# A change to a kernel

A Trainium2 kernel in raw Bass. Each change is traced through the code before it is run; then its result is given, and at the end why.

## The inputs

From the reference program:

~~~python
kernel_name = 'mk_sandwich_d1_jaxref_r4_e6cff5'
~~~

The reference program's inputs, by name, type and shape:

~~~text
L0_attn_x: float32 [8, 2048, 256]
L0_attn_Wk: float32 [256, 256]
L0_attn_Wq: float32 [256, 256]
L0_attn_Wv: float32 [256, 256]
L0_attn_Wo: float32 [256, 256]
L0_attn_bo: float32 [256]
L0_ffn_W_r: float32 [256, 256]
L0_ffn_W_k: float32 [256, 256]
L0_ffn_W_v: float32 [256, 256]
L0_ffn_mu_r: float32 [256]
L0_ffn_mu_k: float32 [256]
~~~

## The kernel

This version passes the check below. Parts that the changes do not touch are left out, as marked.

~~~python
from contextlib import ExitStack
import concourse.bass as bass
from concourse import mybir
F32 = mybir.dt.float32
F16 = mybir.dt.float16
ALU = mybir.AluOpType
ACT = mybir.ActivationFunctionType
AX = mybir.AxisListType
P = 128
HALF = P // 2
def sandwich(nc, x, Wk, Wq, Wv, Wo, bo, W_r, W_k, W_v, mu_r, mu_k, out):
    B, L, A = x.shape
    H, HS, M, ITERS = 16, 16, 64, 6
    KB = A // P
    HB = H // KB
    PAIRS, PB = H // 2, H // 2 // KB
    CH = 512
    NC, NT = L // CH, CH // P
    DEN = L // M
    TM = P // DEN
    EPS = 1e-5
    QSCALE = HS ** -0.5
    assert HS * HB == P and M == HALF and NC == 4 and NT == 4
    ctx = ExitStack()
    with ctx:
        def sb(name, shape, dt=F32, c=ctx):
            return c.enter_context(nc.sbuf_tensor(name, shape, dt))
        def sem(name):
            return ctx.enter_context(nc.semaphore(name))
        bank = [ctx.enter_context(nc.psum_tensor(f"bank{i}", [P, 512], F32)) for i in range(2)]
# ... lines 31 to 43 stand in the diff
        eye15 = sb("eye15", [P, M], F16)
        eye13 = sb("eye13", [P, M], F16)
        WS = 16.0
        w16 = sb("w16", [P, 3, 2, KB, A], F16)
# ... lines 48 to 52 left out
        mu = sb("mu", [P, 2, KB])
        const_made = sem("const_made")
        weights_in = sem("weights_in")
# ... lines 56 to 64 stand in the diff
        ROWS = range(GR)
        NTL = NC * NT
        wq = sb("wq", [P, KB, A], c=part1)
# ... lines 68 to 84 left out
        X = [sb(f"X{s}", [P, PAIRS, M], c=part1) for s in ROWS]
# ... lines 86 to 134 left out
        part2 = ctx.enter_context(ExitStack())
        block = ctx.enter_context(nc.Block())
        part1.close()
# ... lines 138 to 145 stand in the diff
        q_stack = sb("q_stack", [P, PAIRS, P], F16, c=part2)
# ... lines 147 to 157 stand in the diff
        rr3 = sb("rr3", [P, PAIRS], c=part2)
        un = sb("un", [P, PAIRS, HS], c=part2)
        zt = sb("zt", [P, PAIRS, M], c=part2)
        wbd = sb("wbd", [P, PAIRS, 2, HS], c=part2)
        p1 = sb("p1", [P, PAIRS, CH], c=part2)
        oT = sb("oT", [P, KB, CH], c=part2)
        yy = sb("yy", [P, NT, A], c=part2)
        xres = sb("xres", [P, NT, A], c=part2)
        xm = [sb(f"xm{i}", [P, NT, A], c=part2) for i in range(3)]
# ... lines 167 to 175 left out
        def hold(eng):
            eng.sem_inc(held[eng.engine], 1)
        class Norm:
# ... lines 179 to 201 left out
            def root(self, act, g, c):
# ... lines 203 to 207 left out
                nc.scalar.activation(self.rstd[c % self.copies][:, :], self.ln[:, :], ACT.Exp,
                                     scale=-0.5).then_inc(self.rstd_made, 1)
# ... lines 210 to 220 left out
        setup2 = sem("setup2")
# ... lines 222 to 224 left out
        bank_drained = [sem(f"bank{i}_drained") for i in range(2)]
        wide_full = [sem(f"wide{i}_full") for i in range(2)]
        wide_drained = [sem(f"wide{i}_drained") for i in range(2)]
        acc_full = [sem(f"acc{i}_full") for i in range(2)]
        acc_drained = [sem(f"acc{i}_drained") for i in range(2)]
        x_hi = sem("x_hi")
        q_hi = sem("q_hi")
        k_hi = sem("k_hi")
# ... lines 233 to 246 stand in the diff
        xm_made = sem("xm_made")
        x2h_read = sem("x2h_read")
        carry = sem("carry")
        dx_made = sem("dx_made")
        xr_made = sem("xr_made")
        xk_made = sem("xk_made")
        sg_ln = sem("sg_ln")
        sg_made = sem("sg_made")
# ... lines 255 to 277 stand in the diff
                "V": (1, 0, 0), "D": (1, 0, 0), "E": (0, 2, 0), "H": (1, 0, 1), "O": (1, 0, 0), "N": (0, 0, 0),
                "XA": (0, 0, 0), "OA": (0, 0, 0), "NA": (0, 0, 0), "TA": (0, 0, 0), "GA": (0, 0, 0),
                "GB": (0, 0, 0), "GS": (0, 0, 0), "T": (1, 0, 0), "G1": (1, 0, 1), "G2": (1, 0, 0),
                ("G1", NC - 1): (2, 0, 0)}
        def gate_key_banks(at, c):
            u = at["G1", c]
            if c < NC - 1:
                return acc, acc_full, acc_drained, u.acc
            return bank, bank_full, bank_drained, u.bank + 1
# ... lines 287 to 297 left out
        def part2_program(eng, stage):
            at, _ = uses(PRO, (0, 0, 0))
            for key in PRO:
                if key[0] in stage:
                    stage[key[0]](at, 0, key[1])
            with eng.Fori(0, B - 1) as b:
                base = [p + b * n for p, n in zip(pro_n, body_n)]
                at, _ = uses(BODY, base)
                for key in BODY:
                    if key[0] in stage:
                        stage[key[0]](at, b + 1 if key[0] in NEXT else b, key[1])
            base = [p + (B - 1) * n for p, n in zip(pro_n, body_n)]
            at, _ = uses(LAST, base)
            for key in LAST:
                if key[0] in stage:
                    stage[key[0]](at, B - 1, key[1])
        @block.sync
        def _(sp):
# ... lines 316 to 338 left out
            sp.wait_ge(p_pe, len(pe_steps) * B // GR)
            sp.wait_ge(setup2, 8)
            def load_q(b):
                load_bd(q_bd, False, 0, b, q_bd_in)
                src = lm_dram[bass.ds(b, 1)].rearrange("a p (t w k m) -> p (a t) w k m", t=2, w=2, k=KB)
                for slot, t in enumerate((0, 1, 0)):
                    for h in range(HB):
                        q, j = h // 2, h % 2
                        r = slice(32 * slot + HS * j, 32 * slot + HS * (j + 1))
                        sp.dma_start(q_stack[r, q::PB, j * M:(j + 1) * M],
                                     src[h * HS:(h + 1) * HS, t, 0, :, :]).then_inc(q_stack_in, 16)
            def load_bd(dst, lo, key, b, done):
                n = 2 if lo else 1
                src = lm_dram[bass.ds(b, 1)].rearrange("a p (t w k m) -> p (a t) w k m", t=2, w=2, k=KB)
                for h in range(HB):
# ... lines 354 to 359 stand in the diff
                    hold(sp)
                src = x[bass.ds(b, 1), c * CH:(c + 1) * CH, :].rearrange("a (t p) n -> p (a t) n", p=P)
                sp.dma_start(xin[c % 2][:, :, :], src).then_inc(x_in[c % 2], 16)
            def stage_X(at, b, c):
                if c == 0:
                    if not isinstance(b, int):
                        sp.wait_ge(m3_max, b)
                        hold(sp)
                    load_bd(kA_bd, False, 1, b, kA_bd_in)
                    if isinstance(b, int):
                        load_q(b)
                if isinstance(b, int):
                    load_x(b, c)
# ... lines 373 to 378 stand in the diff
                hold(sp)
                for slot, src in enumerate((kh, kh, kl)):
                    for q in range(PB):
                        sp.dma_start(k_stack[32 * slot:32 * slot + 32, q::PB, c * CH:(c + 1) * CH],
                                     src[32 * q:32 * q + 32, :, :]).then_inc(k_stack_in, 16)
            def stage_F(at, b, c):
# ... lines 385 to 394 stand in the diff
                if not isinstance(b, int):
                    load_x(b + 1, 0)
                    load_x(b + 1, 1)
                    sp.wait_ge(q_bd_free, b + 1)
                    hold(sp)
                    load_q(b + 1)
            def stage_E(at, b, c):
                sp.wait_ge(xm_made, b * NC + c)
                hold(sp)
                src = x[bass.ds(b, 1), c * CH:(c + 1) * CH, :].rearrange("a (t p) n -> p (a t) n", p=P)
                sp.dma_start(xres[:, :, :], src).then_inc(res_in[c % 2], 16)
            def stage_GA(at, b, c):
                sp.wait_ge(fin_made, b * NC + c + 1)
# ... lines 408 to 415 stand in the diff
        def _(pool):
            g = nc.gpsimd
            g.memset(ident[:, :], 0.0).then_inc(const_made, 1)
            g.memset(pool_w[:, :], 1.0 / DEN).then_inc(const_made, 1)
# ... lines 420 to 426 stand in the diff
            o = M - TM
            g.affine_select(out=pool_w[:, :], in_=pool_w[:, :], compare_op=ALU.is_ge, fill=0.0, base=DEN * o,
                            pattern=[[-DEN, 2 * M - TM]], channel_multiplier=1).then_inc(const_made, 1)
            pool.wait_ge(const_made, 8)
            g.affine_select(out=pool_w[:, :], in_=pool_w[:, :], compare_op=ALU.is_ge, fill=0.0,
                            base=DEN - 1 - DEN * o, pattern=[[DEN, 2 * M - TM]],
                            channel_multiplier=-1).then_inc(const_made, 1)
            g.affine_select(out=head_mask[:, :], in_=head_mask[:, :], compare_op=ALU.is_ge, fill=0.0, base=0,
                            pattern=[[-HS, HB]], channel_multiplier=1).then_inc(const_made, 1)
            pool.wait_ge(const_made, 10)
            g.affine_select(out=head_mask[:, :], in_=head_mask[:, :], compare_op=ALU.is_ge, fill=0.0,
                            base=HS - 1, pattern=[[HS, HB]], channel_multiplier=-1).then_inc(const_made, 1)
            op = ones_pair[:, :].rearrange("p (h d) -> p h d", h=2)
            g.affine_select(out=op, in_=op, compare_op=ALU.is_ge, fill=0.0, base=0,
                            pattern=[[-M, 2], [0, HS]], channel_multiplier=1).then_inc(const_made, 1)
# ... lines 442 to 450 stand in the diff
                for t in (XT_bd, ST_bd, ZT_bd):
                    g.memset(t[s][:, :, :, :], 0.0).then_inc(p_zero, 1)
            pool.wait_ge(p_pe, len(pe_steps) * B // GR)
            pool.wait_ge(p_dve, len(dve_steps) * B // GR)
            pool.wait_ge(lm_out, 16 * B)
# ... lines 456 to 470 stand in the diff
                pool.wait_ge(norm_y.applied, n + 1)
                pool.wait_ge(fin_made, b * NC + max(c - 2, 0))
                g.tensor_tensor(xm[c % 3][:, :, :], yy[:, :, :], xres[:, :, :],
                                ALU.add).then_inc(xm_made, 1)
            def stage_T(at, b, c):
                u, n = at["T", c].bank, b * NC + c
                pool.wait_ge(xk_made, n)
                pool.wait_ge(carry, n + 1)
                for k in range(KB):
                    pool.wait_ge(bank_drained[k], u + 1)
                g.tensor_tensor(xkT[:, :, :], x2T[:, :, 1:CH + 1], x2T[:, :, 0:CH],
                                ALU.subtract).then_inc(dx_made, 1)
            def stage_GA(at, b, c):
# ... lines 484 to 488 left out
        def _(act):
            sc = nc.scalar
# ... lines 491 to 498 left out
            with act.Fori(0, B // GR) as i:
# ... lines 500 to 553 left out
                for s in ROWS:
# ... lines 555 to 557 left out
                    act.dma_start(zt_dram[bass.ds(n, 1)].rearrange("a p n -> p (a n)"),
                                  X[s][:, :, :].rearrange("p a m -> p (a m)")).then_inc(zt_out, 16)
            act.wait_ge(p_pe, len(pe_steps) * B // GR)
            act.wait_ge(p_dve, len(dve_steps) * B // GR)
            act.wait_ge(lm_out, 16 * B)
            act.wait_ge(zt_out, 16 * B)
            def stage_X(at, b, c):
                if not (isinstance(b, int) and c < 2):
                    act.wait_ge(norm_x.applied, b * NC + c - 1)
                norm_x.root(act, b * NC + c, c)
            def stage_R(at, b, c):
                u = at["R", c].bank
                for k in range(KB):
# ... lines 571 to 581 stand in the diff
                    sc.activation(kh[:, k, :], acc[k][:, :], ACT.Copy, scale=1.0 / WS).then_inc(k_hi, 1)
                for j in range(2):
                    act.wait_ge(bank_full[j], u + 2)
                    sc.activation(vv[:, c * NT + 2 * j:c * NT + 2 * j + 2, :],
                                  bank[j][:, :].rearrange("p (t n) -> p t n", t=2), ACT.Copy, scale=1.0 / WS)\
                        .then_inc(bank_drained[j], 1)
            def stage_F(at, b, c):
                u = at["F", 0].wide
                for t in range(c * NT, (c + 1) * NT):
                    act.wait_ge(wide_full[t % 2], u + t // 2 + 1)
                    if t >= 2:
                        act.wait_ge(e3_read, b * (NC * NT - 1) + t - 1)
                    sc.activation(e3[t % 2][:, :], wide[t % 2][:, :], ACT.Exp).then_inc(wide_drained[t % 2], 1)
            def stage_W(at, b, c):
                a = at["W", 0].acc
                act.wait_ge(acc_full[0], a + 1)
                sc.activation(uT[:, :], acc[0][:, 0:KB * P], ACT.Copy).then_inc(acc_drained[0], 1)
                act.wait_ge(acc_full[1], a + 1)
                sc.activation(rs3[:, :], acc[1][:, 0:256], ACT.Copy).then_inc(acc_drained[1], 1)
            def stage_V(at, b, c):
                u = at["V", 0].bank
                for j in range(2):
                    r = slice(j * HALF, (j + 1) * HALF)
                    act.wait_ge(bank_full[j], u + 1)
                    act.wait_ge(setup2, 8)
                    sc.activation(wbd[r, :, j, :], bank[j][r, 0:PAIRS * HS].rearrange("p (a d) -> p a d", a=PAIRS),
# ... lines 608 to 625 stand in the diff
                    sc.activation(oT[:, k, :], bank[k][:, :], ACT.Ln).then_inc(bank_drained[k], 1)
                    act.wait_ge(bank_drained[k], u + 1)
                    sc.activation(oT[:, k, :], oT[:, k, :], ACT.Exp, scale=-1.0).then_inc(rc_made, 1)
# ... lines 629 to 632 left out
            def stage_T(at, b, c):
                u, n = at["T", c].bank, b * NC + c
                act.wait_ge(carry, n + 1)
                for k in range(KB):
                    act.wait_ge(bank_full[k], u + 1)
                    sc.activation(x2T[:, k, 1:CH + 1], bank[k][:, :], ACT.Copy).then_inc(bank_drained[k], 1)
            def stage_G1(at, b, c):
# ... lines 640 to 645 left out
                src, full, drained, a = gate_key_banks(at, c)
# ... lines 647 to 649 left out
            def stage_GB(at, b, c):
# ... lines 651 to 655 left out
                for j in range(2):
                    act.wait_ge(bank_drained[j], u + 1)
                sc.activation(sg[:, :, :], sg[:, :, :], ACT.Ln, bias=1.0).then_inc(sg_ln, 1)
                act.wait_ge(sg_ln, n + 1)
                sc.activation(sg[:, :, :], sg[:, :, :], ACT.Exp, scale=-1.0).then_inc(sg_made, 1)
            def stage_GA(at, b, c):
# ... lines 662 to 664 left out
            part2_program(act, {"X": stage_X, "GB": stage_GB, "R": stage_R, "A": stage_A, "V": stage_V,
                                "D": stage_D, "F": stage_F, "W": stage_W, "E": stage_E, "H": stage_H,
                                "OA": stage_OA, "NA": stage_NA, "T": stage_T, "G1": stage_G1, "GA": stage_GA})
        @block.vector
        def _(dve):
            v = nc.vector
            dve.wait_ge(const_made, NCONST)
# ... lines 672 to 677 stand in the diff
                dve.wait_ge(w16_hi, w + 1)
                v.scalar_tensor_tensor(out=w16[:, w, 1, :, :], in0=src[:, :, :], scalar=WS, in1=w16[:, w, 0, :, :],
                                       op0=ALU.mult, op1=ALU.subtract).then_inc(w16_lo, 1)
# ... lines 681 to 683 left out
            with dve.Fori(0, B // GR) as i:
# ... lines 685 to 797 left out
            dve.wait_ge(p_pe, len(pe_steps) * B // GR)
            dve.wait_ge(lm_out, 16 * B)
            dve.wait_ge(zt_out, 16 * B)
            def stage_X(at, b, c):
                dve.wait_ge(x_in[c % 2], 16 * (b * 2 + c // 2 + 1))
                norm_x.stats(dve, xin[c % 2], b * NC + c, c)
            def stage_XA(at, b, c):
                if not (isinstance(b, int) and c < 2):
                    dve.wait_ge(xhat_read, b * NC + c - 1)
                norm_x.apply(dve, xhat[c % 2], xin[c % 2], b * NC + c, c)
            def stage_R(at, b, c):
                for k in range(KB):
                    dve.wait_ge(x_hi, (b * NC + c) * KB + k + 1)
                    v.tensor_tensor(xT[:, 1, k, :], bank[k][:, :], xT[:, 0, k, :],
# ... lines 812 to 821 stand in the diff
                    v.scalar_tensor_tensor(out=kl[:, k, :], in0=acc[k][:, :], scalar=1.0 / WS, in1=kh[:, k, :],
                                           op0=ALU.mult, op1=ALU.subtract).then_inc(acc_drained[k], 1)
            def row_maxima(at, b, c, half):
                u = at[f"B{half + 1}", c]
                for j in (2 * half, 2 * half + 1):
                    dve.wait_ge(wide_full[j % 2], u.wide + 1)
                    v.tensor_reduce(m3[:, 2 * j:2 * j + 2, c], wide[j % 2][:, :].rearrange("p (a n) -> p a n", a=2),
                                    AX.X, ALU.max).then_inc(wide_drained[j % 2], 1)
            def token_maxima(at, b, c, half):
# ... lines 831 to 837 stand in the diff
                dve.wait_ge(wide_drained[1], u.wide)
                v.tensor_reduce(m3m[:, :], m3[:, :, :], AX.X, ALU.max).then_inc(m3_max, 1)
                dve.wait_ge(setup2, 8)
                for k in range(KB):
                    dve.wait_ge(bank_full[k], u.bank + 1)
                    v.tensor_scalar(q_stack[3 * 32:P, k * PB:(k + 1) * PB, :],
                                    bank[k][3 * 32:P, :].rearrange("p (a n) -> p a n", a=PB), -1.0, None,
                                    ALU.mult).then_inc(bank_drained[k], 1)
            def stage_W(at, b, c):
                u = at["W", 0].bank
                dve.wait_ge(bank_full[1], u + 1)
                v.reciprocal(rr3[:, :], bank[1][:, 0:PAIRS]).then_inc(bank_drained[1], 1)
                dve.wait_ge(bank_full[0], u + 1)
                dve.wait_ge(bank_drained[1], u + 1)
# ... lines 852 to 857 left out
            def stage_H(at, b, c):
                a, n = at["H", c].acc, b * NC + c
                for k in range(KB):
                    dve.wait_ge(acc_full[k], a + 1)
                    dve.wait_ge(rc_made, n * KB + k + 1)
                    v.tensor_tensor(oT[:, k, :], acc[k][:, :], oT[:, k, :], ALU.mult).then_inc(acc_drained[k], 1)
# ... lines 864 to 908 left out
            def stage_GA(at, b, c):
# ... lines 910 to 920 left out
        def _(pe):
            mm = nc.tensor.matmul
            tr = nc.tensor.transpose
# ... lines 924 to 1009 left out
                            pe.wait_ge(p_act, of(act_steps, i, "ZTbd", it, s))
                            product(pb[s][1], ZT_bd[s], ST_d[s]).then_inc(p_pe, 1)
                        product(pb[s][0], ST_bd[s], ZT_d[s]).then_inc(p_pe, 1)
# ... lines 1013 to 1018 stand in the diff
                pe.wait_ge(norm_x.applied, n + 1)
                for k in range(KB):
                    pe.wait_ge(bank_drained[k], u.bank)
                    for t in range(NT):
                        ins = tr(bank[k][:, t * P:(t + 1) * P], xhat[c % 2][:, t, k * P:(k + 1) * P], ident[:, :])
                    ins.then_inc(bank_full[k], 1)
            def stage_A(at, b, c):
                u = at["A", c]
                for o in range(KB):
                    pe.wait_ge(bank_drained[o], u.bank)
                for w, dst, drained, n, full in ((0, bank, bank_drained, u.bank, bank_full),
                                                 (1, acc, acc_drained, u.acc, acc_full)):
                    for o in range(KB):
                        pe.wait_ge(drained[o], n)
                        for i, (k, wt, xt) in enumerate(TERMS):
                            ins = mm(dst[o][:, :], w16[:, w, wt, k, o * P:(o + 1) * P], xT[:, xt, k, :],
                                     start=(i == 0), stop=(i == len(TERMS) - 1))
                            if w == 0 and o == 0 and i == 0:
                                ins.then_inc(xhat_read, 1)
                        ins.then_inc(full[o], 1)
                for j in range(2):
                    pe.wait_ge(bank_drained[j], u.bank + 1)
                    for t in range(2):
                        tok = slice((2 * j + t) * P, (2 * j + t + 1) * P)
                        for i, (k, wt, xt) in enumerate(TERMS):
                            ins = mm(bank[j][:, t * A:(t + 1) * A], xT[:, xt, k, tok], w16[:, 2, wt, k, :],
                                     start=(i == 0), stop=(i == len(TERMS) - 1))
                    ins.then_inc(bank_full[j], 1)
            def row_maxima(at, b, c, half):
                u, a0 = at[f"B{half + 1}", c], at["A", c]
                span = slice(c * CH, (c + 1) * CH)
                for k in range(KB):
                    pe.wait_ge(acc_drained[k], a0.acc + 1)
                if c == 0:
                    pe.wait_ge(q_bd_in, 16 * HB * (b + 1))
                for j in (2 * half, 2 * half + 1):
                    pe.wait_ge(wide_drained[j % 2], u.wide)
# ... lines 1056 to 1060 left out
                    ins.then_inc(wide_full[j % 2], 1)
            def token_maxima(at, b, c, half):
                u = at[f"C{half + 1}", c]
                for k in range(KB):
                    pe.wait_ge(bank_drained[k], at["A", c].bank + 1)
                if c == 0:
# ... lines 1067 to 1075 stand in the diff
                u = at["M", 0]
                for j in range(2):
                    pe.wait_ge(bank_drained[j], u.bank)
                    pe.wait_ge(wide_drained[j], u.wide)
                    pe.wait_ge(acc_drained[j], u.acc)
                pe.wait_ge(m3_max, b + 1)
                for k in range(KB):
                    for q in range(PB):
                        a = k * PB + q
                        ins = mm(bank[k][3 * 32:P, q * P:(q + 1) * P], m3m[:, a:a + 1].to_broadcast([P, 32]),
                                 ident[:, :], start=True, stop=True)
                    ins.then_inc(bank_full[k], 1)
            def stage_F(at, b, c):
# ... lines 1089 to 1112 left out
                for t in range(c * NT, (c + 1) * NT):
                    pe.wait_ge(wide_drained[t % 2], u.wide + t // 2)
                    tok = slice(t * P, (t + 1) * P)
# ... lines 1116 to 1123 left out
            def stage_W(at, b, c):
# ... lines 1125 to 1138 left out
            def stage_V(at, b, c):
                u, w = at["V", 0].bank, at["W", 0].bank + 1
                pe.wait_ge(zt_in, 16 * (b + 1))
                pe.wait_ge(bank_drained[0], w)
                for j in range(2):
                    pe.wait_ge(bank_drained[j], u)
                hold(pe)
                for j in range(2):
                    r = slice(j * HALF, (j + 1) * HALF)
                    for a in range(PAIRS):
                        ins = mm(bank[j][r, a * HS:(a + 1) * HS], zt[r, a, :], un[r, a, :], start=True, stop=True)
                    ins.then_inc(bank_full[j], 1)
            def stage_D(at, b, c):
                u = at["D", c]
# ... lines 1153 to 1185 stand in the diff
                        pe.wait_ge(bank_drained[k], u.bank)
                        pe.wait_ge(acc_drained[k], u.acc)
                    for a in (2 * j, 2 * j + 1):
                        r = slice(32 * (a % PB), 32 * (a % PB) + 32)
# ... lines 1190 to 1197 stand in the diff
                        s_.then_inc(bank_full[k], 1)
                        o_.then_inc(acc_full[k], 1)
            def stage_O(at, b, c):
                u, h = at["O", c].bank, at["H", c].acc
                for k in range(KB):
                    pe.wait_ge(acc_drained[k], h + 1)
                for j in range(2):
                    pe.wait_ge(bank_drained[j], u)
                    for t in range(2):
                        dst = bank[j][:, t * A:(t + 1) * A]
                        tok = slice((2 * j + t) * P, (2 * j + t + 1) * P)
# ... lines 1209 to 1219 left out
            def stage_G1(at, b, c):
                u, n = at["G1", c].bank, b * NC + c
                pe.wait_ge(xr_made, n + 1)
                for j in range(2):
                    pe.wait_ge(bank_drained[j], u)
                    for t in range(2):
                        tok = slice((2 * j + t) * P, (2 * j + t + 1) * P)
# ... lines 1227 to 1233 left out
                dst, full, drained, a = gate_key_banks(at, c)
# ... lines 1235 to 1240 left out
            def stage_G2(at, b, c):
                u, n = at["G2", c].bank, b * NC + c
                pe.wait_ge(ka_made, n + 1)
                for j in range(2):
                    pe.wait_ge(bank_drained[j], u)
                    for t in range(2):
                        tok = slice((2 * j + t) * P, (2 * j + t + 1) * P)
# ... lines 1248 to 1273 left out
~~~

## The check

Each version is built for the chip and then run in the instruction-level simulator with its race detector on. The run must end, and the outputs must be finite and agree with the reference within bounds. A version can fail by a data race, a semaphore race, a deadlock, NaN or inf, wrong values, a read of memory that it has not written, or a refusal by the build. The simulator fills memory that was never written with NaN and refuses most reads of bytes that still belong to an earlier tile. The race detector takes semaphore waits and drains, with what follows from them, as order. Queue order serves between TensorE's matmuls and transposes, except in the row-tile case below; on another engine it does not order a compute instruction's write after an earlier compute instruction's read, whatever the distance. It also counts as data races, when nothing orders them, two engines on one PSUM bank and 32-partition quadrant, reads included; two matmuls from different row tiles of one tiling mode into one bank and quadrant; and two Pool instructions in which different Q7 cores both read or both write the same 16 partitions, the cores being counted from each operand's start partition. A wait on an engine's compute instruction covers its earlier compute instructions. Most reads of SBUF or PSUM bytes last written under another tensor's name are refused, padding included.

## Change 1, to the kernel above

~~~diff
--- before.py
+++ after.py
@@ -31,13 +31,15 @@
         wide = [ctx.enter_context(nc.psum_tensor(f"wide{i}", [P, 1024], F32)) for i in range(2)]
         acc = [ctx.enter_context(nc.psum_tensor(f"acc{i}", [P, 512], F32)) for i in range(2)]
         lm_dram = nc.dram_tensor("landmarks", [B, P, 4 * KB * M], F16).ap()
+        q_dram = nc.dram_tensor("queries", [B, 2, A, L], F16).ap()
+        m_dram = nc.dram_tensor("maxima", [B, H, L], F16).ap()
         zt_dram = nc.dram_tensor("inverse", [B, P, PAIRS * M], F32).ap()
         ident = sb("ident", [P, P])
         pool_w = sb("pool_w", [P, 2 * M - TM])
         head_mask = sb("head_mask", [P, HB])
         ones_pair = sb("ones_pair", [P, 2 * HS])
         ones32 = sb("ones32", [P, 32])
-        neg_sel = sb("neg_sel", [P, PAIRS, P], F16)
+        kE_st = sb("kE_st", [P, PAIRS, P], F16)
         eye = sb("eye", [P, M])
         ident16 = sb("ident16", [P, P], F16)
         eye7 = sb("eye7", [P, M], F16)
@@ -56,9 +58,10 @@
         w16_hi = sem("w16_hi")
         w16_lo = sem("w16_lo")
         eyes_made = sem("eyes_made")
+        sel_made = sem("sel_made")
         wT_full = sem("wT_full")
         wT_drained = sem("wT_drained")
-        NCONST = 15
+        NCONST = 14
         NW = 7 + 1 + 2
         part1 = ctx.enter_context(ExitStack())
         GR = 4
@@ -138,8 +141,9 @@
         xin = [sb(f"xin{i}", [P, NT, A], c=part2) for i in range(2)]
         xhat = [sb(f"xhat{i}", [P, NT, A], c=part2) for i in range(2)]
         xT = sb("xT", [P, 2, KB, CH], F16, c=part2)
-        qh = sb("qh", [P, KB, L], F16, c=part2)
-        ql = sb("ql", [P, KB, L], F16, c=part2)
+        qh = [sb(f"qh{i}", [P, KB, CH], F16, c=part2) for i in range(2)]
+        ql = sb("ql", [P, KB, CH], F16, c=part2)
+        qE = [sb(f"qE{i}", [P, PAIRS, CH], F16, c=part2) for i in range(2)]
         kh = sb("kh", [P, KB, CH], F16, c=part2)
         kl = sb("kl", [P, KB, CH], F16, c=part2)
         k_stack = sb("k_stack", [P, PAIRS, L], F16, c=part2)
@@ -147,11 +151,10 @@
         vv = sb("vv", [P, L // P, A], c=part2)
         m3 = sb("m3", [P, PAIRS, NC], c=part2)
         m3m = sb("m3m", [P, PAIRS], c=part2)
-        m1 = sb("m1", [P, L // P, H], c=part2)
+        m1 = sb("m1", [P, 2, NT, H], c=part2)
         m1T = sb("m1T", [P, CH], F16, c=part2)
         q_bd = sb("q_bd", [P, 1, KB, HB, M], F16, c=part2)
         kA_bd = sb("kA_bd", [P, 1, KB, HB, M], F16, c=part2)
-        kE_bd = sb("kE_bd", [P, 2, KB, HB, M], F16, c=part2)
         e3 = [sb(f"e3{i}", [P, 2 * 512], c=part2) for i in range(2)]
         uT = sb("uT", [P, KB * P], c=part2)
         rs3 = sb("rs3", [P, 256], c=part2)
@@ -233,14 +236,18 @@
         m3_max = sem("m3_max")
         q_bd_in = sem("q_bd_in")
         kA_bd_in = sem("kA_bd_in")
-        kE_bd_in = sem("kE_bd_in")
+        kE_in = sem("kE_in")
+        q_out = sem("q_out")
+        m_out = sem("m_out")
+        qE_in = [sem(f"qE_in{i}") for i in range(2)]
+        qE_free = sem("qE_free")
         k_stack_in = sem("k_stack_in")
         q_stack_in = sem("q_stack_in")
         NKS = 3 * 4
+        NKE = 3 * HB
         zt_in = sem("zt_in")
         q_bd_free = sem("q_bd_free")
         zt_free = sem("zt_free")
-        k_bd_free = sem("k_bd_free")
         e3_read = sem("e3_read")
         rc_made = sem("rc_made")
         res_in = [sem(f"res_in{i}") for i in range(2)]
@@ -255,23 +262,28 @@
         ka_made = sem("ka_made")
         fin_made = sem("fin_made")
         fin_out = [sem(f"fin_out{i}") for i in range(2)]
-        NEXT = ("X", "XA", "R", "A", "B1", "B2", "C1", "C2", "M", "F")
-        PRO = [("X", 0), ("X", 1), ("XA", 0), ("R", 0), ("XA", 1), ("A", 0), ("X", 2), ("B1", 0), ("R", 1),
-               ("B2", 0), ("XA", 2), ("C1", 0), ("A", 1), ("C2", 0), ("X", 3), ("B1", 1), ("R", 2), ("B2", 1),
-               ("XA", 3), ("C1", 1), ("A", 2), ("C2", 1), ("B1", 2), ("R", 3), ("B2", 2), ("C1", 2), ("A", 3),
-               ("C2", 2), ("B1", 3), ("B2", 3), ("C1", 3), ("C2", 3), ("M", 0),
-               ("F", 0), ("F", 1), ("F", 2), ("F", 3)]
-        BODY = [("W", 0), ("D", 0), ("E", 0), ("V", 0), ("X", 0), ("H", 0), ("D", 1), ("O", 0), ("XA", 0),
-                ("E", 1), ("R", 0), ("OA", 0), ("N", 0), ("A", 0), ("X", 1), ("NA", 0), ("XA", 1), ("B1", 0),
-                ("H", 1), ("B2", 0), ("T", 0), ("D", 2), ("TA", 0), ("O", 1), ("R", 1), ("C1", 0), ("OA", 1),
-                ("G1", 0), ("C2", 0), ("E", 2), ("N", 1), ("X", 2), ("XA", 2), ("GB", 0), ("A", 1), ("NA", 1),
-                ("B1", 1), ("H", 2), ("B2", 1), ("T", 1), ("G2", 0), ("D", 3), ("TA", 1), ("O", 2), ("R", 2),
-                ("GS", 0), ("C1", 1), ("OA", 2), ("GA", 0), ("G1", 1), ("C2", 1), ("E", 3), ("N", 2), ("X", 3),
-                ("XA", 3), ("GB", 1), ("A", 2), ("NA", 2), ("B1", 2), ("H", 3), ("B2", 2), ("T", 2), ("G2", 1),
-                ("TA", 2), ("O", 3), ("R", 3), ("GS", 1), ("C1", 2), ("OA", 3), ("GA", 1), ("A", 3), ("C2", 2),
-                ("B1", 3), ("G1", 2), ("B2", 3), ("C1", 3), ("C2", 3), ("M", 0), ("GB", 2), ("N", 3),
-                ("NA", 3), ("F", 0), ("T", 3), ("G2", 2), ("GS", 2), ("F", 1), ("TA", 3), ("GA", 2), ("G1", 3),
-                ("F", 2), ("GB", 3), ("G2", 3), ("GS", 3), ("GA", 3), ("F", 3)]
+        NEXT = ("X", "XA", "R", "A", "B1", "B2", "C1", "C2", "D", "M", "F")
+        PRO = [("X", 0), ("X", 1), ("XA", 0), ("R", 0), ("XA", 1), ("A", 0)]
+        for i in range(NC):
+            PRO += [("B1", i)]
+            PRO += [("X", i + 2)] if i + 2 < NC else []
+            PRO += [("R", i + 1)] if i + 1 < NC else []
+            PRO += [("B2", i)]
+            PRO += [("XA", i + 2)] if i + 2 < NC else []
+            PRO += [("C1", i), ("C2", i), ("D", i)]
+            PRO += [("A", i + 1)] if i + 1 < NC else []
+        PRO += [("M", 0), ("F", 0), ("F", 1), ("F", 2), ("F", 3)]
+        BODY = [("W", 0), ("X", 0), ("E", 0), ("V", 0), ("XA", 0), ("R", 0), ("H", 0), ("X", 1), ("A", 0), ("B1", 0),
+                ("XA", 1), ("B2", 0), ("O", 0), ("C1", 0), ("OA", 0), ("C2", 0), ("N", 0), ("D", 0), ("NA", 0)]
+        for i in range(1, NC):
+            BODY += [("E", i), ("T", i - 1), ("R", i), ("TA", i - 1), ("H", i), ("A", i)]
+            BODY += [("X", i + 1)] if i + 1 < NC else []
+            BODY += [("B1", i), ("G1", i - 1)]
+            BODY += [("XA", i + 1)] if i + 1 < NC else []
+            BODY += [("B2", i), ("GB", i - 1), ("O", i), ("C1", i), ("OA", i), ("G2", i - 1), ("GS", i - 1), ("C2", i),
+                     ("N", i), ("D", i), ("GA", i - 1), ("NA", i)]
+        BODY += [("M", 0), ("F", 0), ("T", 3), ("F", 1), ("TA", 3), ("G1", 3), ("F", 2), ("GB", 3), ("G2", 3),
+                 ("GS", 3), ("GA", 3), ("F", 3)]
         LAST = [k for k in BODY if k[0] not in NEXT]
         USES = {"X": (0, 0, 0), "R": (1, 0, 0), "A": (2, 0, 1), "B1": (0, 1, 0), "B2": (0, 1, 0),
                 "C1": (0, 1, 0), "C2": (0, 1, 0), "M": (1, 0, 0), "F": (0, 2, 0), "W": (1, 0, 1),
@@ -354,6 +366,31 @@
                     r = slice(h * HS, (h + 1) * HS)
                     for t in range(n):
                         sp.dma_start(dst[r, t, :, h, :], src[r, t, key, :, :]).then_inc(done, 16)
+            def load_k(b):
+                src = lm_dram[bass.ds(b, 1)].rearrange("a p (t w k m) -> p (a t) w k m", t=2, w=2, k=KB)
+                for slot, t in enumerate((0, 0, 1)):
+                    for h in range(HB):
+                        q, j = h // 2, h % 2
+                        r = slice(32 * slot + HS * j, 32 * slot + HS * (j + 1))
+                        sp.dma_start(kE_st[r, q::PB, j * M:(j + 1) * M],
+                                     src[h * HS:(h + 1) * HS, t, 1, :, :]).then_inc(kE_in, 16)
+            def load_qE(b, c):
+                n = b * NC + c
+                sp.wait_ge(q_out, 32 * (n + 1))
+                hold(sp)
+                sp.wait_ge(m_out, 16 * (n + 1))
+                hold(sp)
+                if not (isinstance(n, int) and n < 2):
+                    sp.wait_ge(qE_free, n - 1)
+                    hold(sp)
+                span = slice(c * CH, (c + 1) * CH)
+                for slot, t in enumerate((0, 1, 0)):
+                    sp.dma_start(qE[c % 2][32 * slot:32 * slot + 32, :, :],
+                                 q_dram[bass.ds(b, 1), t, :, span].rearrange("a (q r) n -> r (a q) n", r=32))\
+                        .then_inc(qE_in[c % 2], 16)
+                sp.dma_start(qE[c % 2][3 * 32:3 * 32 + 2, :, :],
+                             m_dram[bass.ds(b, 1), :, span].rearrange("a (q j) n -> j (a q) n", j=2))\
+                    .then_inc(qE_in[c % 2], 16)
             def load_x(b, c):
                 if not (isinstance(b, int) and c < 2):
                     sp.wait_ge(norm_x.applied, b * NC + c - 1)
@@ -373,6 +410,33 @@
             def stage_XA(at, b, c):
                 if not isinstance(b, int) and c < 2:
                     load_x(b, c + 2)
+            def stage_A(at, b, c):
+                u, n = at["A", c].bank, b * NC + c
+                span = slice(c * CH, (c + 1) * CH)
+                sp.wait_ge(q_hi, KB * (n + 1))
+                hold(sp)
+                sp.dma_start(q_dram[bass.ds(b, 1), 0, :, span].rearrange("a (k p) n -> p (a k) n", p=P),
+                             qh[c % 2][:, :, :]).then_inc(q_out, 16)
+                for k in range(KB):
+                    sp.wait_ge(bank_drained[k], u + 1)
+                hold(sp)
+                sp.dma_start(q_dram[bass.ds(b, 1), 1, :, span].rearrange("a (k p) n -> p (a k) n", p=P),
+                             ql[:, :, :]).then_inc(q_out, 16)
+            def stage_D(at, b, c):
+                for j in range(2):
+                    sp.wait_ge(bank_drained[j], at["D", c].bank + 1)
+                hold(sp)
+                sp.dma_start(m_dram[bass.ds(b, 1), :, c * CH:(c + 1) * CH].rearrange("a h n -> (a h) n"),
+                             m1T[0:H, :]).then_inc(m_out, 16)
+            def stage_M(at, b, c):
+                if isinstance(b, int):
+                    load_qE(0, 0)
+                    load_qE(0, 1)
+            def stage_H(at, b, c):
+                if c + 2 < NC:
+                    load_qE(b, c + 2)
+                elif not isinstance(b, int):
+                    load_qE(b + 1, c + 2 - NC)
             def stage_B1(at, b, c):
                 for k in range(KB):
                     sp.wait_ge(acc_drained[k], at["A", c].acc + 1)
@@ -385,10 +449,11 @@
                 if c:
                     return
                 if not isinstance(b, int):
-                    sp.wait_ge(k_bd_free, b)
+                    sp.wait_ge(qE_free, NC * b)
+                    hold(sp)
                     sp.wait_ge(zt_free, b)
                     hold(sp)
-                load_bd(kE_bd, True, 1, b, kE_bd_in)
+                load_k(b)
                 sp.dma_start(zt[:, :, :].rearrange("p a m -> p (a m)"),
                              zt_dram[bass.ds(b, 1)].rearrange("a p n -> p (a n)")).then_inc(zt_in, 16)
             def stage_W(at, b, c):
@@ -408,8 +473,8 @@
                 hold(sp)
                 dst = out[bass.ds(b, 1), c * CH:(c + 1) * CH, :].rearrange("a (t p) n -> p (a t) n", p=P)
                 sp.dma_start(dst, ob[c % 2][:, :, :]).then_inc(fin_out[c % 2], 16)
-            part2_program(sp, {"X": stage_X, "B1": stage_B1, "XA": stage_XA, "F": stage_F, "W": stage_W,
-                               "E": stage_E, "GA": stage_GA})
+            part2_program(sp, {"X": stage_X, "A": stage_A, "B1": stage_B1, "D": stage_D, "M": stage_M, "XA": stage_XA,
+                               "F": stage_F, "W": stage_W, "E": stage_E, "H": stage_H, "GA": stage_GA})
             for i in range(2):
                 sp.wait_ge(fin_out[i], 16 * B * NC // 2)
         @block.gpsimd
@@ -420,7 +485,7 @@
             g.memset(head_mask[:, :], 1.0).then_inc(const_made, 1)
             g.memset(ones_pair[:, :], 1.0).then_inc(const_made, 1)
             g.memset(ones32[:, :], 1.0).then_inc(const_made, 1)
-            g.memset(neg_sel[:, :, :], 0.0).then_inc(const_made, 1)
+            g.memset(kE_st[:, :, :], 0.0).then_inc(const_made, 1)
             pool.wait_ge(const_made, 6)
             g.affine_select(out=ident[:, :], in_=ident[:, :], compare_op=ALU.not_equal, fill=1.0, base=0,
                             pattern=[[-1, P]], channel_multiplier=1).then_inc(const_made, 1)
@@ -442,9 +507,6 @@
             pool.wait_ge(const_made, 12)
             g.affine_select(out=op, in_=op, compare_op=ALU.is_ge, fill=0.0, base=M - 1,
                             pattern=[[M, 2], [0, HS]], channel_multiplier=-1).then_inc(const_made, 1)
-            ns = neg_sel[:, :, :].rearrange("k p (j m) -> k p j m", j=2)
-            g.affine_select(out=ns, in_=ns, compare_op=ALU.not_equal, fill=-1.0, base=0,
-                            pattern=[[-2, PAIRS], [-1, 2], [0, M]], channel_multiplier=1).then_inc(const_made, 1)
             pool.wait_ge(const_made, 7)
             g.tensor_tensor(eye[:, :], ident[:, 0:M], ident[:, M:P], ALU.add).then_inc(const_made, 1)
             for s in ROWS:
@@ -456,15 +518,15 @@
             pool.wait_ge(zt_out, 16 * B)
             g.memset(q_bd[:, :, :, :, :], 0.0).then_inc(setup2, 1)
             g.memset(kA_bd[:, :, :, :, :], 0.0).then_inc(setup2, 1)
-            g.memset(kE_bd[:, :, :, :, :], 0.0).then_inc(setup2, 1)
             g.memset(wbd[:, :, :, :], 0.0).then_inc(setup2, 1)
             g.memset(q_stack[:, :, :], 0.0).then_inc(setup2, 1)
-            pool.wait_ge(setup2, 5)
+            for i in range(2):
+                pool.wait_ge(setup2, 4 + i)
+                g.memset(qE[i][3 * 32:P, :, :], 0.0).then_inc(setup2, 1)
+            pool.wait_ge(setup2, 6)
             g.memset(k_stack[3 * 32:P, :, :], 0.0).then_inc(setup2, 1)
-            pool.wait_ge(setup2, 6)
+            pool.wait_ge(setup2, 7)
             g.memset(k_stack[3 * 32:3 * 32 + 1, :, :], 1.0).then_inc(setup2, 1)
-            pool.wait_ge(setup2, 7)
-            g.memset(m1T[:, :], 0.0).then_inc(setup2, 1)
             def stage_OA(at, b, c):
                 n = b * NC + c
                 pool.wait_ge(res_in[c % 2], 16 * (b * 2 + c // 2 + 1))
@@ -571,11 +633,12 @@
                     act.wait_ge(bank_full[k], u + 1)
                     sc.activation(xT[:, 0, k, :], bank[k][:, :], ACT.Copy).then_inc(x_hi, 1)
             def stage_A(at, b, c):
-                u, a = at["A", c].bank, at["A", c].acc
-                span = slice(c * CH, (c + 1) * CH)
+                u, a, n = at["A", c].bank, at["A", c].acc, b * NC + c
+                if not (isinstance(n, int) and n < 2):
+                    act.wait_ge(q_out, 32 * (n - 1))
                 for k in range(KB):
                     act.wait_ge(bank_full[k], u + 1)
-                    sc.activation(qh[:, k, span], bank[k][:, :], ACT.Copy, scale=QSCALE / WS).then_inc(q_hi, 1)
+                    sc.activation(qh[c % 2][:, k, :], bank[k][:, :], ACT.Copy, scale=QSCALE / WS).then_inc(q_hi, 1)
                 act.wait_ge(k_stack_in, 16 * NKS * (b * NC + c))
                 for k in range(KB):
                     act.wait_ge(acc_full[k], a + 1)
@@ -608,18 +671,22 @@
                                   ACT.Copy).then_inc(bank_drained[j], 1)
             def stage_D(at, b, c):
                 u = at["D", c]
+                act.wait_ge(m_out, 16 * (b * NC + c))
                 for j in range(2):
                     act.wait_ge(bank_full[j], u.bank + 1)
                     sc.activation(m1T[0:H, j * 256:(j + 1) * 256], bank[j][0:H, 0:256],
                                   ACT.Copy).then_inc(bank_drained[j], 1)
             def stage_E(at, b, c):
+                exponentials(at, c, (0, 1))
+            def exponentials(at, c, which):
                 u = at["E", c]
-                for j in range(PAIRS // 2):
+                for j in which:
                     act.wait_ge(wide_full[j % 2], u.wide + j // 2 + 1)
                     sc.activation(p1[:, 2 * j:2 * j + 2, :], wide[j % 2][:, :].rearrange("p (a n) -> p a n", a=2),
                                   ACT.Exp).then_inc(wide_drained[j % 2], 1)
             def stage_H(at, b, c):
                 u, n = at["H", c].bank, b * NC + c
+                exponentials(at, c, (2, 3))
                 for k in range(KB):
                     act.wait_ge(bank_full[k], u + 1)
                     act.wait_ge(acc_drained[k], at["H", c].acc)
@@ -672,6 +739,9 @@
             v.tensor_copy(ident16[:, :], ident[:, :]).then_inc(eyes_made, 1)
             for dst, scale in ((eye7, -7.0 * SS), (eye15, 15.0 * SS * SS), (eye13, 13.0 * SS * SS)):
                 v.tensor_scalar(dst[:, :], eye[:, :], scale, None, ALU.mult).then_inc(eyes_made, 1)
+            v.tensor_scalar(kE_st[3 * 32:P, :, :].rearrange("p a (j m) -> p a j m", j=2),
+                            ident[3 * 32:P, 3 * 32:3 * 32 + 2].unsqueeze(1).unsqueeze(3).to_broadcast([32, PAIRS, 2, M]),
+                            -1.0, None, ALU.mult).then_inc(sel_made, 1)
             dve.wait_ge(eyes_made, 4)
             full = [P, PAIRS, M]
             for w, src in enumerate((wq, wk, wv)):
@@ -812,10 +882,10 @@
                                     ALU.subtract).then_inc(bank_drained[k], 1)
             def stage_A(at, b, c):
                 u, n = at["A", c], b * NC + c
-                span = slice(c * CH, (c + 1) * CH)
+                dve.wait_ge(q_out, 32 * n)
                 for k in range(KB):
                     dve.wait_ge(q_hi, n * KB + k + 1)
-                    v.scalar_tensor_tensor(out=ql[:, k, span], in0=bank[k][:, :], scalar=QSCALE / WS, in1=qh[:, k, span],
+                    v.scalar_tensor_tensor(out=ql[:, k, :], in0=bank[k][:, :], scalar=QSCALE / WS, in1=qh[c % 2][:, k, :],
                                            op0=ALU.mult, op1=ALU.subtract).then_inc(bank_drained[k], 1)
                 for k in range(KB):
                     dve.wait_ge(k_hi, n * KB + k + 1)
@@ -831,7 +901,7 @@
                 u = at[f"C{half + 1}", c]
                 for t in (2 * half, 2 * half + 1):
                     dve.wait_ge(wide_full[t % 2], u.wide + 1)
-                    v.tensor_reduce(m1[:, c * NT + t, :], wide[t % 2][:, :].rearrange("p (h m) -> p h m", h=H),
+                    v.tensor_reduce(m1[:, c % 2, t, :], wide[t % 2][:, :].rearrange("p (h m) -> p h m", h=H),
                                     AX.X, ALU.max).then_inc(wide_drained[t % 2], 1)
             def stage_M(at, b, c):
                 u = at["M", 0]
@@ -1013,6 +1083,7 @@
             pe.wait_ge(p_act, len(act_steps) * B // GR)
             pe.wait_ge(p_dve, len(dve_steps) * B // GR)
             pe.wait_ge(w16_lo, 3)
+            pe.wait_ge(sel_made, 1)
             TERMS = [(k, wt, xt) for k in range(KB) for wt, xt in ((0, 0), (0, 1), (1, 0))]
             def stage_R(at, b, c):
                 u, n = at["R", c], b * NC + c
@@ -1067,9 +1138,9 @@
                     pe.wait_ge(kA_bd_in, 16 * HB * (b + 1))
                 for t in (2 * half, 2 * half + 1):
                     pe.wait_ge(wide_drained[t % 2], u.wide)
-                    tok = slice(c * CH + t * P, c * CH + (t + 1) * P)
+                    tok = slice(t * P, (t + 1) * P)
                     for k in range(KB):
-                        ins = mm(wide[t % 2][:, k * 512:(k + 1) * 512], qh[:, k, tok],
+                        ins = mm(wide[t % 2][:, k * 512:(k + 1) * 512], qh[c % 2][:, k, tok],
                                  kA_bd[:, 0, k, :, :].rearrange("p h m -> p (h m)"), start=True, stop=True)
                     ins.then_inc(wide_full[t % 2], 1)
             def stage_M(at, b, c):
@@ -1153,33 +1224,28 @@
                 for j in range(2):
                     pe.wait_ge(bank_drained[j], u.bank)
                     for t in range(2):
-                        ins = tr(bank[j][0:H, t * P:(t + 1) * P], m1[:, c * NT + 2 * j + t, :], ident[:, :])
+                        ins = tr(bank[j][0:H, t * P:(t + 1) * P], m1[:, c % 2, 2 * j + t, :], ident[:, :])
                     ins.then_inc(bank_full[j], 1)
+            def scores(at, c, j):
+                pe.wait_ge(wide_drained[j % 2], at["E", c].wide + j // 2)
+                for i2 in range(2):
+                    ins = mm(wide[j % 2][:, i2 * CH:(i2 + 1) * CH], kE_st[:, 2 * j + i2, :], qE[c % 2][:, 2 * j + i2, :],
+                             start=True, stop=True)
+                ins.then_inc(wide_full[j % 2], 1)
             def stage_E(at, b, c):
-                u = at["E", c]
                 if c == 0:
-                    pe.wait_ge(kE_bd_in, 16 * 2 * HB * (b + 1))
-                for j in range(2):
-                    pe.wait_ge(bank_drained[j], at["D", c].bank + 1)
-                span = slice(c * CH, (c + 1) * CH)
-                for j in range(PAIRS // 2):
-                    pe.wait_ge(wide_drained[j % 2], u.wide + j // 2)
-                    for i2 in range(2):
-                        a = 2 * j + i2
-                        k, q = a // PB, a % PB
-                        dst = wide[j % 2][:, i2 * CH:(i2 + 1) * CH]
-                        kb = [kE_bd[:, e, k, 2 * q:2 * q + 2, :].rearrange("p h m -> p (h m)") for e in range(2)]
-                        mm(dst, neg_sel[:, a, :], m1T[:, :], start=True, stop=False)
-                        mm(dst, kb[0], qh[:, k, span], start=False, stop=False)
-                        mm(dst, kb[0], ql[:, k, span], start=False, stop=False)
-                        ins = mm(dst, kb[1], qh[:, k, span], start=False, stop=True)
-                    ins.then_inc(wide_full[j % 2], 1)
+                    pe.wait_ge(kE_in, 16 * NKE * (b + 1))
+                pe.wait_ge(qE_in[c % 2], 64 * (b * 2 + c // 2 + 1))
+                scores(at, c, 0)
+                scores(at, c, 1)
             def stage_H(at, b, c):
                 u, e = at["H", c], at["E", c].wide
                 if c == 0:
                     for j in range(2):
                         pe.wait_ge(bank_drained[j], at["V", 0].bank + 1)
                 for j in range(PAIRS // 2):
+                    if j < 2:
+                        scores(at, c, j + 2)
                     pe.wait_ge(wide_drained[j % 2], e + j // 2 + 1)
                     k = 2 * j // PB
                     if j % 2 == 0:
@@ -1190,8 +1256,8 @@
                         s_ = mm(bank[k][r, :], ones_pair[:, :], p1[:, a, :], start=True, stop=True)
                         if a == 0 and c == 0:
                             s_.then_inc(zt_free, 1)
-                        if a == 0 and c == NC - 1:
-                            s_.then_inc(k_bd_free, 1)
+                        if a == 2:
+                            s_.then_inc(qE_free, 1)
                         o_ = mm(acc[k][r, :], wbd[:, a, :, :].rearrange("p h d -> p (h d)"), p1[:, a, :], start=True,
                                 stop=True)
                     if j % 2 == 1:
~~~

### Trace

1. The hunks in order.
- DRAM tensors `q_dram` and `m_dram` are added; `neg_sel` becomes `kE_st` [P, PAIRS, P].
- `sel_made` is added and `NCONST` goes from 15 to 14.
- `qh` becomes two chunk buffers, `ql` one chunk buffer, `qE` two stacks; `m1` shrinks to two chunks and `kE_bd` goes.
- New semaphores are `kE_in`, `q_out`, `m_out`, `qE_in[2]` and `qE_free`; `kE_bd_in` and `k_bd_free` go.
- `NEXT`, `PRO` and `BODY` are reordered, and D moves to the next batch.
- SP gets `load_k`, `load_qE` and stages A, D, M, H; F is altered.
- Pool drops two memsets and the `neg_sel` select, and clears `qE[i][96:128]`.
- ACT stages A, D, E, H change; DVE changes the selector, `ql` and `m1`; PE changes C, D, E, H.

2. Does the constant count close? Six memsets give 6, `ident` 7, `pool_w` 8 and 9, `head_mask` 10 and 11, `op` 12 and 13, `eye` 14. That is `NCONST = 14`, and the intermediate waits 6, 8, 10, 12, 7 keep their meaning. `setup2`: four memsets, then `qE` at 5 and 6, `k_stack` at 7 and 8. The total stays 8, as `sp.wait_ge(setup2, 8)` needs.

3. Are the new operands complete? A=256 gives KB=2, PAIRS=8, PB=4. `kE_st` rows 0..95 come from `load_k`, with off-diagonal zeros from Pool's memset. Rows 96..127 come from DVE: minus `ident[96:128, 96:98]`, so row 96 is -1 for j=0 and row 97 is -1 for j=1. `qE` rows 0..95 hold qh, ql, qh against kh, kh, kl, rows 96..97 the maxima, and rows 98..127 zeros. One 128-row product equals the four removed ones. DVE waits `NCONST` first and PE waits `sel_made`, so those bytes are written before use.

4. Space: `qh`, `ql`, `kE_bd` and the old `m1` give back 16384+4096+1024 = 21504 bytes per partition. The new buffers take 4096+2048+16384+512 = 23040. Growth is 1536 bytes; the full total lies partly in omitted lines.

5. Can the split of E over E and H break the wide count? E has two uses of each wide buffer: scores 0 and 1 at E, 2 and 3 at H. Between E(i) and H(i) `BODY` has only T, R, TA (for i=0: V, XA, R), none of which uses wide. `exponentials` on ACT splits the same way, so producers and consumers agree.

6. Can SP block itself? H(c) loads chunk c+2 of b, or c-2 of b+1. At H(2) the next batch's A(0) and D(0) were issued earlier; at H(3) A(1) and D(1) were. `qE_free >= n-1` is met by PE in H of chunk n-2, at `a == 2`, after scores 3 is issued. TensorE matmuls complete in program order, so that increment covers the stack reads. No cycle appears. Each `qE_in` parity is reloaded only after PE has consumed the previous 64.

7. `m_out`: ACT's D(n) waits `16 * n` before writing `m1T`, and SP's DMA of D(n) waits for the ACT drains. Two such DMAs cannot be in flight together, so its counts are exact.

8. Is `q_out` equally serial? For chunk n, SP issues the hi DMA after `sp.wait_ge(q_hi, KB * (n + 1))`, and the lo DMA after both `bank_drained`. Both increment the one `q_out` by 16. The waits are ACT `q_out >= 32 * (n - 1)` before `qh[c % 2]`, DVE `q_out >= 32 * n` before `ql`, and SP `32 * (n + 1)` in `load_qE`. The semaphore is new, so these printed lines are all of its waits.

9. First trips. Chunk 0: ACT does not wait, DVE waits 0, SP issues hi(0) and lo(0), up to 32. Chunk 1: ACT skips its wait as n < 2, writes `qh[1]` and raises `q_hi` to 4. SP then issues hi(1), with no wait on `q_out` before it. DVE meanwhile waits `q_out >= 32`, meaning hi(0) and lo(0). At chunk 3 the increments in flight can be hi(2), lo(2), hi(3): 48 in all. There DVE waits `q_out >= 96`, and that value can be reached by hi(2) plus hi(3) with lo(2) unfinished, or by a mix of partial counts.

10. Does another line hold hi(3) back until lo(2) is complete? Between them SP waits for `acc_drained` and D(2)'s `bank_drained`; none derives from the completion of lo(2). PE's R, A and B stages cannot wait on it either. The Trainium skill's DMA page states that completion is not FIFO per issuing engine, and that two DMAs in flight sharing one semaphore let a wait pass early; it asks for one semaphore per in-flight slot. The order of many instructions between A(2) and A(3) is time, not order.

11. A middle trip, n=2: ACT waits `q_out >= 32` before reusing `qh[0]`. DVE waits 64. `load_qE(0, 1)` at M waits 64 with all four chunks issued. The consequence on bytes would be DVE overwriting `ql` while lo(2) still reads it, but the semaphore count itself is the first thing to be unsound. The double buffers `qE` and `ob` have a semaphore per parity; `q_out` does not, although `qh` has two slots.

12. Remaining places. `m1[:, c % 2]` is rewritten two chunks later, after PE's D. `qh[c % 2]` is read by PE's C before A(n+2) in PE order. `kE_st` is reloaded at F after `qE_free >= NC * b`, behind H(3). These close.

13. Forecast: layout, counts and stage order hold together. The fault is `q_out`, shared by overlapping DMAs of consecutive chunks, so that DVE's `q_out >= 96` at chunk 3 can be met by hi(3) in place of lo(2). The overlap follows from missing order rather than timing, so a semaphore race report is expected first, ahead of the `ql` overwrite it permits.

Verdict before the run: it fails with a semaphore race (chance of passing: 17 in 100).

### Result

The version failed with a data race.

~~~text
RaceCondition: Single-core race (core 0)
READ(m1) without proper synchronization with prior op WRITE(m1) which is DVE instruction #950, but this READ is only synchronized with DVE instructions through #949.
Prior Instruction I-4334 : DVE TensorReduce wait:S[wide0_full]>=4 out=[dt.float32@m1_set+32:[[128, 128], [1, 16]]] in=[dt.float32@wide0_set:[[1024, 128], [64, 16], [1, 64]]] op=AluOpType.max axis=AxisListType.X  update:S[wide0_drained]++1
Current Instruction I-9832 :  PE Matmult wait:S[bank1_drained]>=4 out=[dt.float32@bank1_set:[[512, 16], [1, 128]]] in=[dt.float32@ident_set:[[128, 128], [1, 128]], dt.float32@m1_set+32:[[128, 128], [1, 16]]] start_tensor_calc=True stop_tensor_calc=True is_transpose=True tile_size=(128, 32) tile_position=(0, 0) 
~~~

## Trying a fix

PE's transpose reads `m1_set+32`, slot t=2 of an even chunk. DVE #950, the C2 reduction waiting for `wide0_full` 4, writes it and raises `wide0_drained`. PE is ordered only through #949: C2's own `wide_drained` waits cover C1's reductions, and `bank1_drained` >= 4 says nothing of `m1`. The change moved D right behind C2, with no wide use between them, and PE's `stage_D` waits only for banks. It needs the C2 drains. Waiting for `wide_drained[j]` there covers t=2 and then t=3, and t=0 and t=1 as earlier DVE instructions. Separately, steps 8 to 11 hold: at n=3 chunk n's hi DMA can feed `q_out` before chunk n-1's pair is complete. SP must wait `32 * n` before issuing it, which orders it after every increment those waits count.

~~~diff
--- before.py
+++ after.py
@@ -414,4 +414,5 @@
                 u, n = at["A", c].bank, b * NC + c
                 span = slice(c * CH, (c + 1) * CH)
+                sp.wait_ge(q_out, 32 * n)
                 sp.wait_ge(q_hi, KB * (n + 1))
                 hold(sp)
@@ -1223,4 +1224,5 @@
                 u = at["D", c]
                 for j in range(2):
+                    pe.wait_ge(wide_drained[j], at["C2", c].wide + 1)
                     pe.wait_ge(bank_drained[j], u.bank)
                     for t in range(2):
~~~

PE's D now follows the DVE reductions that fill `m1`, and DVE reaches C2 without needing D, so no cycle forms. Each `q_out` pair completes before the next begins, while both DMAs of one pair are always counted together. SP waits only for DMAs it has already issued. No bytes are added. The main remaining risk is another dependency that the long reordering of `BODY` broke in stages partly left out. Chance of passing: 70 in 100.

The patched version passed the check.

The run confirms that the patched version passes; it was not run on a chip. The wait on `wide_drained[j]` cures the `m1` fault and keeps D behind C2. The `q_out` hunk was not tested alone, so neither its need for the check nor its effect is proven. By the code it orders hi(n) behind lo(n-1), and so gives up any overlap of those two DMAs, though `qh` keeps two slots.

## Why change 1 failed

The Trainium skill's architecture page has engines synchronise only through semaphores, so PE may read what DVE wrote only behind a wait that covers the write. In the passing kernel D followed M, where PE waits `wide_drained[j], u.wide` and `m3_max`, after every reduction of that batch. On a chip PE could transpose old or partly written maxima, so the harm is real.

The trace in hindsight. Step 12 fell short: "`m1[:, c % 2]` is rewritten two chunks later, after PE's D." That sentence is true, but it tests only the overwrite and assumes that D's read follows the reduction, so "These close." is false for `m1`. Step 1 had noted that D moves and `m1` shrinks, yet no step asked which wait covers C2's reductions.

Step 13's "layout, counts and stage order hold together" is false for the stage order. Its ranking is wrong too: D(0) stands before A(1) in `PRO`, so the `m1` read is met before hi(1) can be issued. The shared `q_out` of steps 8 to 11 stands: hi(3) is ordered neither after DVE's wait for 96 nor after lo(2), whose increments that wait counts. Whether the checker would report it was not run, since the patched version adds `sp.wait_ge(q_out, 32 * n)` together with the `m1` wait.

To carry over. When a reordering of stages takes a reader out from behind waits that stood before it, recount which wait on the reader's engine, direct or through other engines, still covers the last write of a producer on another engine. A wait on the reader's output bank covers its input only where the instruction that drained the bank is itself the write of that input or ordered after it; here `bank1_drained` >= 4 is met by DVE's R(1), which stands before C2.
